# A change to a kernel

A Trainium2 kernel in Tile for eight cores. Each change is traced through the code before it is run; then its result is given, and at the end why.

## The inputs

From the reference program:

~~~python
kernel_name = 'mk_adj_preln_d1_adj_r2_3ef6f4'
~~~

The reference program's inputs, by name, type and shape, before any split over the cores:

~~~text
x: bfloat16 [2048, 512]
adj: bfloat16 [2048, 2048]
L0_gnn_W1: bfloat16 [512, 64]
L0_gnn_W2: bfloat16 [64, 64]
L0_gnn_W3: bfloat16 [512, 64]
L0_gnn_U1_0: bfloat16 [512, 512]
L0_gnn_U1_1: bfloat16 [512, 512]
L0_gnn_U2_0: bfloat16 [512, 512]
L0_gnn_U2_1: bfloat16 [512, 512]
L0_gnn_gamma: bfloat16 [512]
L0_gnn_beta: bfloat16 [512]
~~~

## The kernel

This version passes the check below.

~~~python
import math
from concourse import mybir
from concourse.libnrt import PhysicalAddress, get_dma_mask_from_physical, logical_to_physical_core_id
from concourse.masks import make_identity
F32 = mybir.dt.float32
BF16 = mybir.dt.bfloat16
ALU = mybir.AluOpType
ACTF = mybir.ActivationFunctionType
AX = mybir.AxisListType
N = 2048
D = 512
DA = 64
EPS = 1e-5
NIT = 10
NE = 7
ND = 1408
NC = 1536
FLOOR = 0.0999 / N
KW = 130
GROUPS = [list(range(8))]
def input_shard_spec():
    rows = (("core_a", "core_b", "hbm"), None)
    return {"x": rows, "adj": rows}
def kernel(tc, ins, outs):
    nc = tc.nc
    x, adj, out = ins["x"], ins["adj"], outs[0]
    V, S, G, T = nc.vector, nc.scalar, nc.gpsimd, nc.tensor
    SYNC = mybir.DependencyInfo(mybir.DependencyClass.Sync, mybir.DependencyReason.DATA)
    E = mybir.EngineType
    with (
        tc.sbuf_pool(name="const", bufs=1) as cp,
        tc.sbuf_pool(name="work", bufs=2) as wp,
        tc.sbuf_pool(name="tiny", bufs=4) as tp,
        tc.psum_pool(name="psL", bufs=3) as psL,
        tc.psum_pool(name="psT", bufs=2) as psT,
        tc.manual_schedule(engines={E.PE, E.DVE, E.Activation, E.Pool}),
    ):
        def acc_tile(shape):
            return psL.tile(shape, F32, name="pl")
        def tr_tile(shape, dt=BF16):
            return psT.tile(shape, dt, name="pt")
        S.preload_act_table_set("natural_log_exp_and_others")
        warm_src = cp.tile([128, 512], BF16, name="warm_src")
        V.memset(warm_src[:], 0.0)
        x_sb = cp.tile([128, 2, D], BF16, name="x_sb")
        for t in range(2):
            nc.sync.dma_start(out=x_sb[:, t, :], in_=x[t * 128 : (t + 1) * 128, :])
        W1 = cp.tile([128, 4, DA], BF16, name="W1")
        WKQ = cp.tile([128, 4, 2 * DA], BF16, name="WKQ")
        W2 = cp.tile([DA, DA], BF16, name="W2")
        nc.sync.dma_start(out=WKQ[:, :, :DA], in_=ins["L0_gnn_W3"][:, :].rearrange("(k p) m -> p k m", p=128))
        nc.sync.dma_start(out=W1[:], in_=ins["L0_gnn_W1"][:, :].rearrange("(k p) m -> p k m", p=128))
        nc.sync.dma_start(out=W2[:], in_=ins["L0_gnn_W2"][:, :])
        adj_sb = cp.tile([128, 2, N], BF16, name="adj_sb")
        for t in range(2):
            nc.sync.dma_start(out=adj_sb[:, t, :], in_=adj[t * 128 : (t + 1) * 128, :])
        gam = cp.tile([128, D], BF16, name="gam")
        bet = cp.tile([128, D], BF16, name="bet")
        ident = cp.tile([128, 128], BF16, name="ident")
        make_identity(nc, ident[:])
        eps_t = cp.tile([128, 1], F32, name="eps_t")
        G.memset(eps_t[:], EPS)
        ones = cp.tile([128, 128], BF16, name="ones")
        G.memset(ones[:], 1.0)
        oF = [[cp.tile([128, m, D], BF16, name="oF%d%d" % (t, m)) for m in (3, 4)] for t in range(2)]
        for o in oF[0] + oF[1]:
            G.memset(o[:], 0.0)
        def warm(src, count, wid=512):
            if count < 1:
                return
            pt = acc_tile([128, 512])
            for _ in range(count):
                T.matmul(pt[:, :wid], lhsT=src[:, :128], rhs=src[:, :wid], start=True, stop=True)
        def copy(eng, dst, src):
            if eng == "v":
                V.tensor_copy(out=dst, in_=src)
            else:
                S.activation(out=dst, in_=src, func=ACTF.Copy)
        def gather(dst, src, pat):
            with tc.collective(replica_groups=GROUPS, shared_outs=[dst], sems=1) as cc:
                (recv,) = cc.sems
                inc = cc.remote_dma_broadcast_einops(dst, src, remote_sem=recv, repeat=pat)
                cc.wait_inc(recv, inc, acquire=[dst])
        def rstd_of(mv, tag):
            rstd = wp.tile([128, 1], F32, name="rstd_" + tag)
            S.activation(out=rstd[:], in_=mv[:, 1:2], func=ACTF.Ln, bias=eps_t[:], scale=1.0)
            S.activation(out=rstd[:], in_=rstd[:], func=ACTF.Exp, scale=-0.5)
            return rstd
        warm(warm_src, 9)
        h = cp.tile([128, 2, D], BF16, name="h")
        hT = cp.tile([128, 4, 256], BF16, name="hT")
        w1t = cp.tile([DA, 4, 128], BF16, name="w1t")
        def bn(src, tag):
            st = wp.tile([128, 6], F32, name="st_" + tag)
            V.bn_stats(out=st[:], in_=src)
            return st
        def aggr(st, tag):
            mv = wp.tile([128, 2], F32, name="mv_" + tag)
            V.bn_aggr(out=mv[:], in_=st[:])
            return mv
        mv0 = aggr(bn(x_sb[:, 0, :], "a"), "a")
        mv1 = aggr(bn(x_sb[:, 1, :], "a"), "a")
        rstd0 = rstd_of(mv0, "a")
        rstd1 = rstd_of(mv1, "a")
        hn = wp.tile([128, D], BF16, name="hn")
        V.tensor_scalar(out=hn[:], in0=x_sb[:, 0, :], scalar1=mv0[:, 0:1], scalar2=rstd0[:], op0=ALU.subtract, op1=ALU.mult)
        nmr = wp.tile([128, 1], F32, name="nmr")
        V.tensor_scalar(out=nmr[:], in0=mv1[:, 0:1], scalar1=rstd1[:], scalar2=-1.0, op0=ALU.mult, op1=ALU.mult)
        V.tensor_scalar(out=h[:, 0, :], in0=hn[:], scalar1=0.0, scalar2=None, op0=ALU.max)
        S.activation(out=h[:, 1, :], in_=x_sb[:, 1, :], func=ACTF.Relu, scale=rstd1[:], bias=nmr[:])
        pw = tr_tile([DA, 4, 128])
        for k in range(4):
            T.transpose(pw[:, k, :], W1[:, k, :], ident[:])
        copy("v", w1t[:], pw[:])
        def transp(src2, dst, t):
            pt = tr_tile([128, 4, 128])
            for k in range(4):
                T.transpose(pt[:, k, :], src2[:, t, k * 128 : (k + 1) * 128], ident[:])
            return lambda eng: copy(eng, dst[:, :, t * 128 : (t + 1) * 128], pt[:])
        def proj(lo, eng):
            dst = cp.tile([DA, 256], BF16, name="pj%d" % lo)
            pk = acc_tile([DA, 256])
            for k in range(4):
                T.matmul(pk[:], lhsT=WKQ[:, k, lo : lo + DA], rhs=hT[:, k, :], start=(k == 0), stop=(k == 3))
            copy(eng, dst[:], pk[:])
            return dst
        adjT = cp.tile([128, 16, 256], BF16, name="adjT")
        def adj_block(t, b, eng):
            pt = tr_tile([128, 4, 128])
            for k in range(4):
                j = b * 4 + k
                T.transpose(pt[:, k, :], adj_sb[:, t, j * 128 : (j + 1) * 128], ident[:])
            copy(eng, adjT[:, b * 4 : b * 4 + 4, t * 128 : (t + 1) * 128], pt[:])
        warm(warm_src, 1)
        transp(h, hT, 0)("v")
        pw2 = acc_tile([128, 4, DA])
        for k in range(4):
            T.matmul(pw2[:, k, :], lhsT=w1t[:, k, :], rhs=W2[:], start=True, stop=True)
        copy("v", WKQ[:, :, DA:], pw2[:])
        transp(h, hT, 1)("s")
        kt = cp.tile([DA, 2, 128], BF16, name="kt")
        KT0 = [cp.tile([DA, 8, 128], BF16, name="KT0%d" % t) for t in range(2)]
        def key(t):
            pk = acc_tile([DA, 128])
            for k in range(4):
                T.matmul(pk[:], lhsT=WKQ[:, k, :DA], rhs=hT[:, k, t * 128 : (t + 1) * 128], start=(k == 0), stop=(k == 3))
            copy("v", kt[:, t, :], pk[:])
        hF = cp.tile([128, 16, D], BF16, name="hF")
        kqF = cp.tile([128, 16, KW], BF16, name="kqF")
        shared = [KT0[0][:], KT0[1][:], hF[:], kqF[:]]
        first_cc = tc.collective(replica_groups=GROUPS, shared_outs=shared, sems=4)
        cc = first_cc.__enter__()
        def share(i, src, pat):
            inc = cc.remote_dma_broadcast_einops(shared[i], src, remote_sem=cc.sems[i], repeat=pat)
            cc.wait_inc(cc.sems[i], inc, acquire=[shared[i]])
        key(0)
        share(0, kt[:, 0, :], "R p f -> S p R f")
        adj_block(0, 0, "s")
        key(1)
        share(1, kt[:, 1, :], "R p f -> S p R f")
        share(2, h[:], "R p t d -> S p (R t) d")
        adj_block(0, 1, "s")
        qt = proj(DA, "v")
        adj_block(0, 2, "v")
        adj_block(0, 3, "s")
        kq = cp.tile([128, 2, KW], BF16, name="kq")
        G.memset(kq[:], 1.0)
        lnf = cp.tile([128, 2], F32, name="lnf")
        G.memset(lnf[:, 0:1], 0.5 * math.log(FLOOR))
        G.memset(lnf[:, 1:2], math.log(FLOOR))
        tab = cp.tile([128, 2, NIT + 1], F32, name="tab")
        for n in range(NIT):
            G.memset(tab[:, 0, n : n + 1], 0.5 ** (n + 1))
            G.memset(tab[:, 1, n : n + 1], -(0.5 ** (n + 1)))
        G.memset(tab[:, 0, NIT : NIT + 1], 0.5 ** NIT)
        G.memset(tab[:, 1, NIT : NIT + 1], 0.0)
        def rows_kq(t, e):
            pk = tr_tile([128, 128], F32)
            for k in range(4):
                T.matmul(pk[:], lhsT=hT[:, k, t * 128 : (t + 1) * 128], rhs=WKQ[:, k, :], start=(k == 0), stop=(k == 3))
            copy(e, kq[:, t, :128], pk[:])
        def half_logits(qt, t, rhs):
            pl = acc_tile([128, 1024])
            for b in range(2):
                T.matmul(pl[:, b * 512 : (b + 1) * 512], lhsT=qt[:, t * 128 : (t + 1) * 128], rhs=rhs(b), start=True, stop=True)
            return pl
        class Row:
            def __init__(self, key, whole=False):
                self.whole = whole
                self.P = cp.tile([128, N], BF16, name="P" + key[1])
                self.mx = wp.tile([128, 2], F32, name="mx")
                self.f = wp.tile([128, 1], F32, name="f")
                self.nm = [None, None]
                self.ss = wp.tile([128, 2], F32, name="ss")
                self.stot = wp.tile([128, 1], F32, name="stot")
                self.w = wp.tile([128, 1], F32, name="w")
                self.fac = wp.tile([128, 2, NIT + 1], F32, name="fac")
                self.df = wp.tile([128, NIT + 1], F32, name="df")
                self.th = wp.tile([128, 1], F32, name="th")
                self.lim = wp.tile([128, 1], F32, name="lim")
                self.half = [None, None]
            def max(self, c):
                r = V.reduce_max(out=self.mx[:, c : c + 1], in_=self.half[c][:], axis=AX.X)
                if self.whole and not c:
                    return r
                self.nm[c] = wp.tile([128, 1], F32, name="nm%d" % c)
                return V.tensor_scalar(out=self.nm[c][:], in0=self.mx[:, c : c + 1], scalar1=self.mx[:, 0:1], scalar2=-1.0, op0=ALU.max, op1=ALU.mult)
            def exp(self, c):
                if c and not self.whole:
                    S.activation(out=self.f[:], in_=self.mx[:, 0:1], func=ACTF.Exp, bias=self.nm[1][:], scale=1.0)
                S.activation(out=self.P[:, c * 1024 : (c + 1) * 1024], in_=self.half[c][:], func=ACTF.Exp,
                             bias=self.nm[1 if self.whole else c][:], scale=1.0, accum_out=self.ss[:, c : c + 1])
            def rescale(self):
                V.tensor_scalar(out=self.P[:, :1024], in0=self.P[:, :1024], scalar1=self.f[:], scalar2=None, op0=ALU.mult)
            def start(self):
                scale = 1.0 if self.whole else self.f[:]
                S.activation(out=self.w[:], in_=self.ss[:, 0:1], func=ACTF.Ln, scale=scale, bias=self.ss[:, 1:2])
                S.activation(out=self.th[:], in_=self.w[:], func=ACTF.Exp, scale=0.5, bias=lnf[:, 0:1])
            def factors(self):
                S.activation(out=self.w[:], in_=self.w[:], func=ACTF.Identity, scale=1.0, bias=lnf[:, 1:2])
                S.activation(out=self.fac[:], in_=tab[:], func=ACTF.Exp, scale=self.w[:])
            def limits(self):
                if self.whole:
                    G.tensor_tensor(out=self.stot[:], in0=self.ss[:, 0:1], in1=self.ss[:, 1:2], op=ALU.add)
                else:
                    G.tensor_scalar(out=self.stot[:], in0=self.ss[:, 0:1], scalar1=self.f[:], scalar2=self.ss[:, 1:2], op0=ALU.mult, op1=ALU.add)
                G.tensor_scalar(out=self.lim[:], in0=self.stot[:], scalar1=0.1, scalar2=None, op0=ALU.mult)
                G.tensor_tensor(out=self.df[:], in0=self.fac[:, 1, :], in1=self.fac[:, 0, :], op=ALU.subtract)
            def act(self, nd=ND):
                self.nd = nd
                self.rl = tp.tile([128, 1], F32, name="rl")
                self.sg = tp.tile([128, 1], F32, name="sg")
                ja = wp.tile([128, N - 1280], BF16, name="ja")
                jb = wp.tile([128, N - 1280], BF16, name="jb")
                S.activation(out=jb[:, : N - nd], in_=self.P[:, nd:], func=ACTF.Sign, bias=self.th[:], scale=-1.0, accum_out=self.sg[:])
                S.activation(out=ja[:, : N - nd], in_=self.P[:, nd:], func=ACTF.Relu, bias=self.th[:], scale=-1.0, accum_out=self.rl[:])
                u = tp.tile([128, 1], F32, name="u")
                G.tensor_scalar(out=u[:], in0=self.sg[:], scalar1=float(N - nd), scalar2=self.th[:], op0=ALU.add, op1=ALU.mult)
                self.u2 = tp.tile([128, 1], F32, name="u2")
                G.tensor_scalar(out=self.u2[:], in0=u[:], scalar1=-0.5, scalar2=self.lim[:], op0=ALU.mult, op1=ALU.add)
            def dve(self, cols):
                jv = wp.tile([128, N], BF16, name="jv")
                self.dr = tp.tile([128, 1], F32, name="dr")
                V.scalar_tensor_tensor(out=jv[:, :cols], in0=self.P[:, :cols], scalar=self.th[:], in1=self.P[:, :cols],
                                       op0=ALU.is_lt, op1=ALU.mult, accum_out=self.dr[:])
            def act_count(self, keep=False):
                self.sg = tp.tile([128, 1], F32, name="sg")
                self.room = tp.tile([128, 1], F32, name="room")
                self.jb = jb = cp.tile([128, 512], BF16, name="jw%d" % keep) if keep else wp.tile([128, N - 1280], BF16, name="jb")
                S.activation(out=jb[:, : N - NC], in_=self.P[:, NC:], func=ACTF.Sign, bias=self.th[:], scale=-1.0, accum_out=self.sg[:])
            def act_room(self):
                S.activation(out=self.room[:], in_=self.sg[:], func=ACTF.Identity, bias=self.goal[:], scale=-0.5)
            def dve_sum(self, op, dst):
                jv = wp.tile([128, N], BF16, name="jv")
                V.tensor_scalar(out=jv[:, :NC], in0=self.P[:, :NC], scalar1=self.th[:], scalar2=None, op0=op, op1=ALU.add, accum_out=dst[:])
            def turn(self, n):
                col = lambda name: tp.tile([128, 1], F32, name=name)
                c1, ld, m1 = col("c1"), col("ld"), col("m1")
                self.act(NC)
                self.dve_sum(ALU.is_lt, c1)
                V.tensor_scalar(out=ld[:], in0=c1[:], scalar1=-float(NC), scalar2=self.th[:], op0=ALU.add, op1=ALU.mult)
                self.dve_sum(ALU.min, m1)
                yield
                sg, room = self.sg, col("room")
                G.tensor_scalar(out=room[:], in0=self.rl[:], scalar1=ld[:], scalar2=self.u2[:], op0=ALU.subtract, op1=ALU.add)
                self.dr = m1
                self.upd(n, room)
                s, g, rt = col("s"), col("g"), col("rt")
                self.goal = col("goal")
                yield
                V.tensor_scalar(out=g[:], in0=sg[:], scalar1=0.5, scalar2=c1[:], op0=ALU.mult, op1=ALU.add)
                V.tensor_tensor(out=s[:], in0=room[:], in1=m1[:], op=ALU.subtract)
                yield
                V.reciprocal(out=rt[:], in_=self.th[:])
                V.tensor_scalar(out=self.goal[:], in0=s[:], scalar1=rt[:], scalar2=g[:], op0=ALU.mult, op1=ALU.add)
            def count(self):
                self.dr = tp.tile([128, 1], F32, name="dr")
                self.dve_sum(ALU.is_lt, self.dr)
            def slack(self):
                u3 = tp.tile([128, 1], F32, name="u3")
                G.tensor_tensor(out=u3[:], in0=self.u2[:], in1=self.rl[:], op=ALU.add)
                return u3
            def upd(self, n, room, eng=G):
                q = tp.tile([128, 1], F32, name="q")
                eng.tensor_scalar(out=q[:], in0=self.dr[:], scalar1=room[:], scalar2=self.df[:, n + 1 : n + 2], op0=ALU.is_le, op1=ALU.mult)
                eng.tensor_scalar(out=self.th[:], in0=q[:], scalar1=self.fac[:, 0, n + 1 : n + 2], scalar2=self.th[:], op0=ALU.add, op1=ALU.mult)
        class Filler:
            def __init__(self, gen):
                self.gen, self.pend, self.cols = gen(self), [], ND
            def later(self, d, fn, cols=ND):
                p = [d, fn, cols]
                self.pend.append(p)
                return p
            def done(self, p):
                while any(p is o for o in self.pend):
                    yield 1
            def slot(self):
                for p in self.pend:
                    p[0] -= 1
                due = [p for p in self.pend if p[0] <= 0]
                self.pend = [p for p in self.pend if p[0] > 0]
                self.cols = max([p[2] for p in due], key=lambda c: abs(c - ND), default=ND)
                for p in due:
                    p[1]()
                if self.gen is not None and next(self.gen, 0) == 0:
                    self.gen = None
            def flush(self):
                while self.gen is not None or self.pend:
                    self.slot()
        def step(r, n, fill=None, hot=False, acted=False):
            nd = fill.cols if fill is not None else ND
            if n < NE - 1:
                if not acted:
                    r.act(nd)
                r.dve(nd)
                r.upd(n, r.slack())
            elif n < NE:
                r.rest = r.turn(n)
                next(r.rest)
                next(r.rest)
            else:
                r.act_count(hot)
                if n == NE:
                    next(r.rest)
                    if r.whole:
                        next(r.rest, None)
                r.count()
                if n == NE and not r.whole:
                    next(r.rest, None)
                r.act_room()
                if r.whole or n < NIT - 1:
                    r.upd(n, r.room)
            if fill is not None:
                fill.slot()
                if hot:
                    warm(r.jb, hot)
        def search(rows, fill, level):
            a, b = rows
            a.dve(N)
            a.upd(0, a.lim, V)
            b.start()
            a.act(1728)
            b.factors()
            fill.cols = 1728
            step(a, 1, fill, acted=True)
            b.limits()
            fill.cols = 1536
            for n in range(NIT - 1):
                if n == NIT - 2:
                    level(True)
                step(b, n, fill)
                if n + 2 < NIT:
                    step(a, n + 2, fill, 9 if n + 4 == NIT else 0)
            fill.flush()
        def mm(po, AT, t, X, at, js, first=0, last=15):
            for j in js:
                T.matmul(po, lhsT=AT[:, j, t * 128 : (t + 1) * 128], rhs=X[:, at(j), :], start=(j == first), stop=(j == last))
        def halves(b, ca, cb, heat, first, own):
            ca.compare(0)
            ca.compare(1)
            ca.product(0)
            step(b, NIT - 1)
            ca.product(1)
            warm(warm_src, heat)
            cb.level()
            ca.compare(2)
            ca.compare(3)
            ca.product(2)
            ca.product(3)
            warm(warm_src, heat - 1)
            cb.spread()
            own()
            cb.compare(0)
            cb.compare(1)
            cb.product(0)
            first()
            cb.compare(2)
            cb.product(1)
            cb.compare(3)
            cb.product(2)
            cb.product(3)
        class Cut:
            def __init__(self, r, AT, t, po, X, sums=None):
                self.ms = {}
                self.r, self.AT, self.t, self.po, self.X, self.sums = r, AT, t, po, X, sums
            def level(self, decide=False):
                r = self.r
                self.pt = pt = tr_tile([128, 128], F32)
                dg = [wp.tile([128, 128], BF16, name="dg%d" % i) for i in range(1 + decide)]
                if decide:
                    two = [wp.tile([128, 128], BF16, name="two%d" % i) for i in range(2)]
                    V.tensor_scalar(out=two[0][:], in0=ident[:], scalar1=r.th[:], scalar2=None, op0=ALU.mult)
                    V.tensor_scalar(out=two[1][:], in0=ident[:], scalar1=r.th[:], scalar2=r.fac[:, 0, NIT : NIT + 1], op0=ALU.mult, op1=ALU.mult)
                    for i, op in enumerate((ALU.is_le, ALU.is_gt)):
                        V.scalar_tensor_tensor(out=dg[i][:], in0=r.dr[:].to_broadcast([128, 128]), scalar=r.room[:], in1=two[i][:], op0=op, op1=ALU.mult)
                else:
                    S.activation(out=dg[0][:], in_=ident[:], func=ACTF.Copy, scale=r.th[:])
                for i, d in enumerate(dg):
                    T.matmul(pt[:], lhsT=ones[:], rhs=d[:], start=(i == 0), stop=(i == decide))
                if decide:
                    warm(warm_src, 3)
            def spread(self, eng="s"):
                self.thb = wp.tile([128, 128], BF16, name="thb")
                copy(eng, self.thb[:], self.pt[:])
            def part(self, c):
                return self.AT[:, c * 4 : c * 4 + 4, self.t * 128 : (self.t + 1) * 128]
            def compare(self, c):
                self.ms[c] = wp.tile([128, 4, 128], BF16, name="m")
                V.tensor_tensor(out=self.ms[c][:], in0=self.part(c), in1=self.thb[:].unsqueeze(1).to_broadcast([128, 4, 128]), op=ALU.is_ge)
            def product(self, c):
                V.tensor_tensor(out=self.part(c), in0=self.ms[c][:], in1=self.part(c), op=ALU.mult)
                self.mul(c)
            def mul(self, c):
                mm(self.po, self.AT, self.t, self.X, at1, range(4 * c, 4 * c + 4))
                if self.sums is not None:
                    for j in range(4 * c, 4 * c + 4):
                        T.matmul(self.sums, lhsT=self.AT[:, j, self.t * 128 : (self.t + 1) * 128], rhs=ones[:, 0:1], start=(j == 0), stop=(j == 15))
        at0 = lambda j: j
        at1 = lambda j: (j % 8) * 2 + j // 8
        def prep(r, early=None):
            a, b = r
            a.exp(1)
            a.rescale()
            a.start()
            a.factors()
            a.limits()
            last = b.max(1)
            if early is not None:
                early()
            b.exp(0)
            b.exp(1)
            return last
        ra, rb = Row("00"), Row("01", True)
        k0 = lambda t: (lambda b: KT0[t][:, 4 * b : 4 * b + 4, :])
        ra.half[0] = half_logits(qt, 0, k0(0))
        adj_block(1, 0, "s")
        adj_block(1, 1, "s")
        ra.half[1] = half_logits(qt, 0, k0(1))
        rb.half[0] = half_logits(qt, 1, k0(0))
        adj_block(1, 2, "s")
        ra.max(0)
        ra.exp(0)
        rows_kq(0, "s")
        rows_kq(1, "s")
        share(3, kq[:], "R p t d -> S p (R t) d")
        first_cc.__exit__(None, None, None)
        ra.max(1)
        rb.max(0)
        rb.half[1] = half_logits(qt, 1, k0(1))
        def more():
            adj_block(1, 3, "s")
        first = prep((ra, rb), more)
        U = {}
        late = []
        for nm in ("U1_1", "U2_1", "U1_0", "U2_0"):
            U[nm] = cp.tile([128, 4, D], BF16, name=nm)
            late.append(nc.sync.dma_start(out=U[nm][:], in_=ins["L0_gnn_" + nm][:, :].rearrange("(k p) m -> p k m", p=128)))
        late.append(nc.sync.dma_start(out=gam[:], in_=ins["L0_gnn_gamma"][:].unsqueeze(0).to_broadcast([128, D])))
        late.append(nc.sync.dma_start(out=bet[:], in_=ins["L0_gnn_beta"][:].unsqueeze(0).to_broadcast([128, D])))
        for i in late:
            tc.add_manual_dep(i.ins, first.ins.name, SYNC, reason="keep the queues free for the key exchange")
        rs = cp.tile([128, 2], F32, name="rs")
        rsum = cp.tile([128, 2], F32, name="rsum")
        Xf1 = cp.tile([128, 2, D], BF16, name="Xf1")
        Xf1T = cp.tile([128, 4, 256], BF16, name="Xf1T")
        wv = cp.tile([128, 2, D], BF16, name="wv")
        wF = cp.tile([128, 16, D], BF16, name="wF")
        def scaled(dst, po, sc):
            return lambda: S.activation(out=dst, in_=po[:], func=ACTF.Copy, scale=sc)
        def adj_mm(Xown, Xfull, t, per):
            po = acc_tile([128, D])
            T.matmul(po[:], lhsT=ident[:], rhs=Xown[:, t, :], start=True, stop=False)
            for j in range(0, 16, per):
                mm(po[:], adjT, t, Xfull, at0, range(j, min(16, j + per)), first=-1)
                yield 1
            return po
        def proj_mm(po, XT, t, Wt, first=True, last=True):
            for k in range(4):
                T.matmul(po[:], lhsT=XT[:, k, t * 128 : (t + 1) * 128], rhs=Wt[:, k, :], start=(first and k == 0), stop=(last and k == 3))
        def fill0(f):
            pr = acc_tile([128, 2])
            for t in range(2):
                for j in range(16):
                    T.matmul(pr[:, t : t + 1], lhsT=adjT[:, j, t * 128 : (t + 1) * 128], rhs=ones[:, 0:1], start=(j == 0), stop=(j == 15))
            def norm():
                V.tensor_scalar(out=rsum[:], in0=pr[:], scalar1=1.0, scalar2=1e-12, op0=ALU.add, op1=ALU.max)
                V.reciprocal(out=rs[:], in_=rsum[:])
            f.later(2, norm)
            yield 1
            got = []
            for t in range(2):
                po = yield from adj_mm(h, hF, t, 8)
                got.append(f.later(2, lambda po=po, t=t: copy("s", Xf1[:, t, :], po[:]), 1536))
            turned = []
            for t in range(2):
                yield from f.done(got[t])
                e = transp(Xf1, Xf1T, t)
                turned.append(f.later(2, lambda e=e: e("v"), 1344))
                yield 1
            for t in range(2):
                yield from f.done(turned[t])
                po = acc_tile([128, D])
                proj_mm(po, Xf1T, t, U["U1_1"])
                sent = f.later(2, scaled(wv[:, t, :], po, rs[:, t : t + 1]), 1568)
                yield 1
            yield from f.done(sent)
            gather(wF[:], wv[:], "R p t d -> S p (R t) d")
        AT0 = cp.tile([128, 16, 256], BF16, name="AT")
        nc.sync.dma_start_transpose(out=AT0[:, :, 0:128], in_=ra.P[:])
        nc.sync.dma_start_transpose(out=AT0[:, :, 128:256], in_=rb.P[:])
        f0 = Filler(fill0)
        pk = [acc_tile([128, KW]), None]
        cut = [Cut(r, AT0, t, pk[t] and pk[t][:], kqF) for t, r in enumerate((ra, rb))]
        search((ra, rb), f0, cut[0].level)
        cut[0].spread()
        kt1 = cp.tile([DA, 2, 128], BF16, name="kt1")
        qt1 = cp.tile([DA, 256], BF16, name="qt1")
        KT1 = [cp.tile([DA, 8, 128], BF16, name="KT1%d" % t) for t in range(2)]
        rows0 = (ra, rb)
        ra, rb = Row("10"), Row("11", True)
        ri0 = [cp.tile([128, 1], F32, name="ri0%d" % t) for t in range(2)]
        kq1 = [cp.tile([128, 128], BF16, name="kq1%d" % t) for t in range(2)]
        xb = cp.tile([128, 2, D], F32, name="xb")
        def kq_cols(t, e):
            pt = tr_tile([DA, 2, 128])
            T.transpose(pt[:, 0, :], kq1[t][:, :DA], ident[:])
            T.transpose(pt[:, 1, :], kq1[t][:, DA:], ident[:])
            copy(e, kt1[:, t, :], pt[:, 0, :])
            copy("s", qt1[:, t * 128 : (t + 1) * 128], pt[:, 1, :])
            gather(KT1[t][:], kt1[:, t, :], "R p f -> S p R f")
        def scale_kq(t):
            V.reciprocal(out=ri0[t][:], in_=pk[t][:, 128:129])
            V.tensor_scalar(out=kq1[t][:], in0=pk[t][:, :128], scalar1=ri0[t][:], scalar2=None, op0=ALU.mult)
        k1 = lambda t: (lambda b: KT1[t][:, 4 * b : 4 * b + 4, :])
        px = [None, None]
        def second():
            pk[1] = acc_tile([128, KW])
            cut[1].po = pk[1][:]
        def exchange():
            scale_kq(0)
            kq_cols(0, "s")
        halves(rows0[1], cut[0], cut[1], 6, exchange, second)
        ra.half[0] = half_logits(qt1, 0, k1(0))
        scale_kq(1)
        ra.max(0)
        kq_cols(1, "s")
        ra.exp(0)
        up = [cp.tile([128, 1], F32, name="up%d" % t) for t in range(2)]
        di = [[cp.tile([128, 128], BF16, name="di%d%d" % (t, i)) for i in range(2)] for t in range(2)]
        for t in range(2):
            d = wp.tile([128, 128], F32, name="d")
            G.tensor_scalar(out=d[:], in0=ident[:], scalar1=rsum[:, t : t + 1], scalar2=None, op0=ALU.mult)
            G.tensor_copy(out=di[t][0][:], in_=d[:])
            G.tensor_tensor(out=di[t][1][:], in0=d[:], in1=di[t][0][:], op=ALU.subtract)
            G.tensor_tensor(out=up[t][:], in0=ri0[t][:], in1=rsum[:, t : t + 1], op=ALU.mult)
        for t in range(2):
            G.tensor_tensor(out=xb[:, t, :], in0=x_sb[:, t, :], in1=bet[:], op=ALU.add)
        rb.half[0] = half_logits(qt1, 1, k1(0))
        rb.max(0)
        px[0] = tr_tile([128, D], F32)
        mm(px[0][:], AT0, 0, hF, at1, range(0, 1))
        ra.half[1] = half_logits(qt1, 0, k1(1))
        ra.max(1)
        rb.half[1] = half_logits(qt1, 1, k1(1))
        mm(px[0][:], AT0, 0, hF, at1, range(1, 16))
        prep((ra, rb))
        px[1] = tr_tile([128, D], F32)
        mm(px[1][:], AT0, 1, hF, at1, range(16))
        base = cp.tile([128, 2, D], F32, name="base")
        vv = cp.tile([128, 2, D], BF16, name="vv")
        vF = cp.tile([128, 16, D], BF16, name="vF")
        Xa1 = cp.tile([128, 2, D], BF16, name="Xa1")
        Xa1T = cp.tile([128, 4, 256], BF16, name="Xa1T")
        def fill1(f):
            def own(po, t):
                for i in range(2):
                    T.matmul(po[:], lhsT=di[t][i][:], rhs=h[:, t, :], start=(i == 0), stop=False)
                proj_mm(po, Xf1T, t, U["U1_0"], first=False, last=False)
                proj_mm(po, Xa1T, t, U["U2_0"], first=False, last=False)
                T.matmul(po[:], lhsT=ident[:], rhs=wv[:, t, :], start=False, stop=False)
            turned = []
            for t in range(2):
                scaled(Xa1[:, t, :], px[t], up[t][:])()
                e = transp(Xa1, Xa1T, t)
                turned.append(f.later(1, lambda e=e: e("v"), 1344))
                yield 1
            for t in range(2):
                yield from f.done(turned[t])
                po = acc_tile([128, D])
                proj_mm(po, Xa1T, t, U["U2_1"])
                sent = f.later(2, scaled(vv[:, t, :], po, rs[:, t : t + 1]), 1568)
                yield 1
            for t in range(2):
                po = acc_tile([128, D])
                own(po, t)
                yield 1
                if t == 0:
                    yield from f.done(sent)
                    gather(vF[:], vv[:], "R p t d -> S p (R t) d")
                for j in range(0, 16, 8):
                    mm(po[:], adjT, t, wF, at0, range(j, j + 8), first=-1)
                    yield 1
                f.later(2, scaled(base[:, t, :], po, rs[:, t : t + 1]), 1568)
        AT1 = cp.tile([128, 16, 256], BF16, name="AT")
        nc.sync.dma_start_transpose(out=AT1[:, :, 0:128], in_=ra.P[:])
        nc.sync.dma_start_transpose(out=AT1[:, :, 128:256], in_=rb.P[:])
        f1 = Filler(fill1)
        cut = [Cut(r, AT1, t, None, vF) for t, r in enumerate((ra, rb))]
        search((ra, rb), f1, cut[0].level)
        cut[0].spread()
        def to_root(cc, t, src):
            for arm in tc.SwitchCoreId([E.Pool], n=128):
                rank = arm.logical % 8
                phys = [logical_to_physical_core_id(arm.logical - rank + r, arm.node_id_4) for r in range(8)]
                mask = [get_dma_mask_from_physical(phys[r], phys[0]) for r in range(8)]
                if rank:
                    root = PhysicalAddress.from_phys(phys[0], node_id=arm.node_id_4)
                    cc.remote_dma(oF[t][rank > 3][:, (rank - 1) % 3 if rank < 4 else rank - 4, :], src[:], remote_sem=cc.sems[2 * t + (rank > 3)], pid=root.pnc, routing_id=root.rid, dma_engine_mask=mask[rank])
                else:
                    cc.wait_entry_barrier(synchronizes=[o[:] for o in oF[t]])
                    for g in range(2):
                        sl = slice(1, 4) if g == 0 else slice(4, 8)
                        cc.wait_inc(cc.sems[2 * t + g], sum(bin(m).count("1") for m in mask[sl]), acquire=[oF[t][g][:]])
        both = [acc_tile([128, 2, D]) for t in range(2)]
        po = [p[:, 0, :] for p in both]
        sums = [p[:, 1, 0:1] for p in both]
        ri1 = [cp.tile([128, 1], F32, name="ri1%d" % t) for t in range(2)]
        for t in range(2):
            cut[t].po, cut[t].sums = po[t], sums[t]
        halves(rb, cut[0], cut[1], 0, lambda: None, lambda: None)
        with tc.collective(replica_groups=GROUPS, shared_outs=[o[:] for p in oF for o in p], sems=4) as cc:
            for t in range(2):
                y = wp.tile([128, D], F32, name="y")
                V.reciprocal(out=ri1[t][:], in_=sums[t])
                V.scalar_tensor_tensor(out=y[:], in0=po[t], scalar=ri1[t][:], in1=base[:, t, :], op0=ALU.mult, op1=ALU.add)
                mv = aggr(bn(y[:], "b"), "b")
                rstd = rstd_of(mv, "b")
                V.scalar_tensor_tensor(out=y[:], in0=y[:], scalar=mv[:, 0:1], in1=gam[:], op0=ALU.subtract, op1=ALU.mult)
                o_sb = cp.tile([128, D], BF16, name="o%d" % t)
                V.scalar_tensor_tensor(out=o_sb[:], in0=y[:], scalar=rstd[:], in1=xb[:, t, :], op0=ALU.mult, op1=ALU.add)
                to_root(cc, t, o_sb)
                rows = out[:, :].rearrange("(r t p) d -> p t r d", t=2, p=128)[:, t]
                nc.scalar.dma_start(out=rows[:, 0], in_=o_sb[:])
                nc.sync.dma_start(out=rows[:, 1:4], in_=oF[t][0][:])
                nc.sync.dma_start(out=rows[:, 4:], in_=oF[t][1][:])
~~~

## The check

Each version is built for the chip and then run in the instruction-level simulator with its race detector on. The run must end, and the outputs must be finite and agree with the reference within bounds. A version can fail by a data race, a semaphore race, a deadlock, NaN or inf, wrong values, a read of memory that it has not written, or a refusal by the build. The simulator fills memory that was never written with NaN and refuses most reads of bytes that still belong to an earlier tile. Tile gives a tile its slot at its first write; tiles of one tag take their slots in the order in which the code first writes them, while other ready work may be reordered; a deadlock over slots is found when the kernel is built.

## Change 1, to the kernel above

~~~diff
--- before.py
+++ after.py
@@ -185,8 +185,8 @@
                 T.matmul(pl[:, b * 512 : (b + 1) * 512], lhsT=qt[:, t * 128 : (t + 1) * 128], rhs=rhs(b), start=True, stop=True)
             return pl
         class Row:
-            def __init__(self, key, whole=False):
-                self.whole = whole
+            def __init__(self, key):
+                self.lead = key[1] == "0"
                 self.P = cp.tile([128, N], BF16, name="P" + key[1])
                 self.mx = wp.tile([128, 2], F32, name="mx")
                 self.f = wp.tile([128, 1], F32, name="f")
@@ -201,29 +201,23 @@
                 self.half = [None, None]
             def max(self, c):
                 r = V.reduce_max(out=self.mx[:, c : c + 1], in_=self.half[c][:], axis=AX.X)
-                if self.whole and not c:
-                    return r
                 self.nm[c] = wp.tile([128, 1], F32, name="nm%d" % c)
                 return V.tensor_scalar(out=self.nm[c][:], in0=self.mx[:, c : c + 1], scalar1=self.mx[:, 0:1], scalar2=-1.0, op0=ALU.max, op1=ALU.mult)
             def exp(self, c):
-                if c and not self.whole:
-                    S.activation(out=self.f[:], in_=self.mx[:, 0:1], func=ACTF.Exp, bias=self.nm[1][:], scale=1.0)
                 S.activation(out=self.P[:, c * 1024 : (c + 1) * 1024], in_=self.half[c][:], func=ACTF.Exp,
-                             bias=self.nm[1 if self.whole else c][:], scale=1.0, accum_out=self.ss[:, c : c + 1])
+                             bias=self.nm[c][:], scale=1.0, accum_out=self.ss[:, c : c + 1])
+            def factor(self):
+                S.activation(out=self.f[:], in_=self.mx[:, 0:1], func=ACTF.Exp, bias=self.nm[1][:], scale=1.0)
             def rescale(self):
                 V.tensor_scalar(out=self.P[:, :1024], in0=self.P[:, :1024], scalar1=self.f[:], scalar2=None, op0=ALU.mult)
             def start(self):
-                scale = 1.0 if self.whole else self.f[:]
-                S.activation(out=self.w[:], in_=self.ss[:, 0:1], func=ACTF.Ln, scale=scale, bias=self.ss[:, 1:2])
+                S.activation(out=self.w[:], in_=self.ss[:, 0:1], func=ACTF.Ln, scale=self.f[:], bias=self.ss[:, 1:2])
                 S.activation(out=self.th[:], in_=self.w[:], func=ACTF.Exp, scale=0.5, bias=lnf[:, 0:1])
             def factors(self):
                 S.activation(out=self.w[:], in_=self.w[:], func=ACTF.Identity, scale=1.0, bias=lnf[:, 1:2])
                 S.activation(out=self.fac[:], in_=tab[:], func=ACTF.Exp, scale=self.w[:])
             def limits(self):
-                if self.whole:
-                    G.tensor_tensor(out=self.stot[:], in0=self.ss[:, 0:1], in1=self.ss[:, 1:2], op=ALU.add)
-                else:
-                    G.tensor_scalar(out=self.stot[:], in0=self.ss[:, 0:1], scalar1=self.f[:], scalar2=self.ss[:, 1:2], op0=ALU.mult, op1=ALU.add)
+                G.tensor_scalar(out=self.stot[:], in0=self.ss[:, 0:1], scalar1=self.f[:], scalar2=self.ss[:, 1:2], op0=ALU.mult, op1=ALU.add)
                 G.tensor_scalar(out=self.lim[:], in0=self.stot[:], scalar1=0.1, scalar2=None, op0=ALU.mult)
                 G.tensor_tensor(out=self.df[:], in0=self.fac[:, 1, :], in1=self.fac[:, 0, :], op=ALU.subtract)
             def act(self, nd=ND):
@@ -322,13 +316,11 @@
                 r.act_count(hot)
                 if n == NE:
                     next(r.rest)
-                    if r.whole:
-                        next(r.rest, None)
                 r.count()
-                if n == NE and not r.whole:
+                if n == NE:
                     next(r.rest, None)
                 r.act_room()
-                if r.whole or n < NIT - 1:
+                if not r.lead or n < NIT - 1:
                     r.upd(n, r.room)
             if fill is not None:
                 fill.slot()
@@ -336,34 +328,32 @@
                     warm(r.jb, hot)
         def search(rows, fill, level):
             a, b = rows
+            a.factors()
+            a.limits()
             a.dve(N)
-            a.upd(0, a.lim, V)
+            a.upd(0, a.lim)
             b.start()
-            a.act(1728)
             b.factors()
-            fill.cols = 1728
-            step(a, 1, fill, acted=True)
             b.limits()
-            fill.cols = 1536
-            for n in range(NIT - 1):
-                if n == NIT - 2:
+            fill.cols = ND
+            step(b, 0, fill)
+            for n in range(1, NIT):
+                step(a, n, fill, 9 if n == NIT - 2 else 0)
+                if n == NIT - 1:
                     level(True)
                 step(b, n, fill)
-                if n + 2 < NIT:
-                    step(a, n + 2, fill, 9 if n + 4 == NIT else 0)
             fill.flush()
         def mm(po, AT, t, X, at, js, first=0, last=15):
             for j in js:
                 T.matmul(po, lhsT=AT[:, j, t * 128 : (t + 1) * 128], rhs=X[:, at(j), :], start=(j == first), stop=(j == last))
-        def halves(b, ca, cb, heat, first, own):
+        def halves(ca, cb, heat, first, own):
             ca.compare(0)
             ca.compare(1)
             ca.product(0)
-            step(b, NIT - 1)
+            ca.compare(2)
             ca.product(1)
             warm(warm_src, heat)
             cb.level()
-            ca.compare(2)
             ca.compare(3)
             ca.product(2)
             ca.product(3)
@@ -419,18 +409,22 @@
         at1 = lambda j: (j % 8) * 2 + j // 8
         def prep(r, early=None):
             a, b = r
+            if early is None:
+                b.exp(0)
+            a.factor()
             a.exp(1)
+            last = b.max(1)
             a.rescale()
+            if early is not None:
+                b.exp(0)
+            b.factor()
             a.start()
-            a.factors()
-            a.limits()
-            last = b.max(1)
+            b.rescale()
             if early is not None:
                 early()
-            b.exp(0)
             b.exp(1)
             return last
-        ra, rb = Row("00"), Row("01", True)
+        ra, rb = Row("00"), Row("01")
         k0 = lambda t: (lambda b: KT0[t][:, 4 * b : 4 * b + 4, :])
         ra.half[0] = half_logits(qt, 0, k0(0))
         adj_block(1, 0, "s")
@@ -517,7 +511,7 @@
         qt1 = cp.tile([DA, 256], BF16, name="qt1")
         KT1 = [cp.tile([DA, 8, 128], BF16, name="KT1%d" % t) for t in range(2)]
         rows0 = (ra, rb)
-        ra, rb = Row("10"), Row("11", True)
+        ra, rb = Row("10"), Row("11")
         ri0 = [cp.tile([128, 1], F32, name="ri0%d" % t) for t in range(2)]
         kq1 = [cp.tile([128, 128], BF16, name="kq1%d" % t) for t in range(2)]
         xb = cp.tile([128, 2, D], F32, name="xb")
@@ -539,7 +533,7 @@
         def exchange():
             scale_kq(0)
             kq_cols(0, "s")
-        halves(rows0[1], cut[0], cut[1], 6, exchange, second)
+        halves(cut[0], cut[1], 6, exchange, second)
         ra.half[0] = half_logits(qt1, 0, k1(0))
         scale_kq(1)
         ra.max(0)
@@ -627,7 +621,7 @@
         ri1 = [cp.tile([128, 1], F32, name="ri1%d" % t) for t in range(2)]
         for t in range(2):
             cut[t].po, cut[t].sums = po[t], sums[t]
-        halves(rb, cut[0], cut[1], 0, lambda: None, lambda: None)
+        halves(cut[0], cut[1], 0, lambda: None, lambda: None)
         with tc.collective(replica_groups=GROUPS, shared_outs=[o[:] for p in oF for o in p], sems=4) as cc:
             for t in range(2):
                 y = wp.tile([128, D], F32, name="y")
~~~

### Trace

1. Hunks in order.
 - `Row.__init__`: `whole` goes and `lead = key[1] == "0"` comes.
 - `max`/`exp`/`factor`/`start`/`limits`: both rows now use a running maximum. Tiles `nm0`, `nm1`, `f`, `ss`, `w`, `stot`.
 - `step`: the `whole` branches go, and the last `upd` is gated on `lead`.
 - `search`: `a.factors()` and `a.limits()` move in. The first `upd` goes to Pool. The interleave changes from (b n, a n+2) to (a n, b n), and b's step 9 moves in.
 - `halves`: argument `b` and its step go, and `compare(2)` moves earlier. Tag `m`.
 - `prep`: reordered, with `b.factor` and `b.rescale` added.
 - Call sites lose `True` and `rb`.

2. Names. Keys are "00", "01", "10", "11", so `key[1]` gives lead for `ra` only. The printed code has no remaining `self.whole` or `r.whole`: `max`, `exp`, `start`, `limits` and `step` are all edited. Both `halves` calls pass five arguments to `halves(ca, cb, heat, first, own)`.

3. Does row b have `nm[0]` before `b.exp(0)`? `rb.max(0)` is issued before `prep` in both layers. With the early return removed it writes `nm0` = -max(mx0, mx0) = -mx0. `b.factor` reads `nm[1]` = -max(mx1, mx0), written by `last = b.max(1)` earlier in code. Row a's `a.factor` reads `nm[1]` from `ra.max(1)`, issued before `prep` in both layers. f = exp(mx0 - max) ≤ 1, so it is finite.

4. The algebra of row b. P's first half carries exp(l - mx0), and `b.rescale` multiplies it by f. `ss[:,0]` stays unscaled, and `start` takes Ln(ss0·f + ss1). `limits` computes ss0·f + ss1 for `stot`. The result is the same quantity as before, with one more bf16 rounding in half the row. `b.start` comes in `search`, after `b.exp(1)` has written `ss[:,1]`. `a.start` follows `a.exp(1)`. No column is read unwritten.

5. Could the in-order queues wait on each other in `prep`?
 - Layer 0, ACT: a.factor, a.exp(1), b.exp(0), b.factor, a.start, adj copy, b.exp(1).
 - Layer 0, DVE: b.max(1), a.rescale, b.rescale.
 - b.factor needs b.max(1), which needs `rb.half[1]` on PE. That is the fourth `pl` tile with three slots, and needs `ra.half[0]` freed by `ra.exp(0)`, already issued.
 - a.rescale needs a.factor, first on ACT. b.rescale needs b.exp(0) and b.factor, neither of which needs a.rescale.
 - Layer 1 puts b.exp(0) first, and it needs only `rb.max(0)`. No cycle.
 - `first.ins` is the `tensor_scalar` returned by `max(1)`, so `add_manual_dep` still has an instruction.

6. Do the transposing DMAs see final P? They are coded after `prep`, so after `b.rescale` and `b.exp(1)`. Tile makes them wait on those writes. Later accesses of P only read. In layer 1, `P0` and `P1` (one buffer each) are first written after all layer-0 reads are in the code, since b's step 9 is now inside `search`.

7. `search` start. `a.factors` (ACT) uses `w` from `a.start`; `a.limits` (Pool) uses `f`, `ss`, `fac`. Then `a.dve(N)` writes `dr`, and `a.upd(0, a.lim)` on Pool reads `dr`, `lim`, `df[:,1]` and `fac[:,0,1]`, all in SBUF. The Trainium skill bars GpSimd from PSUM, and none of these operands is there. Pool already runs the same `upd` in later steps. `b.limits` queues behind it on Pool and needs only ACT results.

8. Trips.
 - step(b,0): nd = 1408, so 640 columns of the 768 in `ja`. Later cols of 1344, 1536 and 1568 leave 704 at most.
 - Middle, n = 6: `turn` runs for a, then b. At n = 7 `act_count` makes a new `sg` while `turn` holds its local one.
 - Live `sg` then: at most a6, b6, a7, which fit the four slots. a6 and b6 are read by `g` in each row's own step 7, before a8 is first written. `room` follows the same pattern.
 - For b, the final `next(r.rest, None)` now follows `count`. `goal` is still written before `act_room` reads it, and `th` is unchanged until `upd`.
 - n = 9: a skips `upd`, leaving `dr` and `room` for `level(True)`, called straight after. b does `upd(9)` with column 10 of 11.
 - Together a updates at 0 to 8 plus the decision in `level`, and b at 0 to 9, the same counts as before.

9. Filler slots: b0 is 1, a_n is 2n, b_n is 2n+1, 19 in all.
 - fill0 hand run: `pr` slot 1, `norm` 3, `adj_mm` 2–5, copies 6 and 8, `Xf1T` copies 8 and 10, `wv` 11 and 12, gather at 12.
 - fill1: px evacuated at 1 and 2, `vv` at 5 and 6, gather at 6, `base` at 10 and 13. At slot 5 the live `pl` tiles are two `vv` products and one own, three slots; slot 8's next own tile comes after both `vv` scales.
 - Both finish before `level` takes a `pt` slot and before the hot warm at slot 16. `pk[0]` is created early but first written in `halves`.

10. PSUM at fill1's start: px[0] and px[1] hold both `pt` slots. Slot 1 issues the scale of px[0] before `transp`, which frees one. The scale needs only `up[0]`, written long before.

11. `halves`, tag `m`, two slots: compare 0, 1, product 0, compare 2 (slot of 0 is free), product 1, compare 3 (slot of 1 is free), products 2, 3. All run on DVE in order, and Tile adds the waits on each reuse. `cb.level` reads `b.th` after `upd(9)`, a Pool write that Tile tracks. The diagonal tile `dg0` has two buffers. `po` groups have one `start` per chain and their own banks, untouched by the move.

12. Reused two-buffer tags across layers: `f` is now written by four rows. The third write (layer 1, a) needs layer 0 a's last read in `limits`, long past. `nm0` likewise ends at `exp(0)`. `th` of layer 0 a ends at `level`, and b's at `cb.level`, both before layer 1's `start`. These tags already existed, so space does not grow.

13. Weighing. No cycle, unwritten read or illegal operand was found. The riskiest new access is the in-place `b.rescale` of P beside its transposing DMA and `b.exp(0)`; the code order of `prep` before `dma_start_transpose(... in_=rb.P[:])`, with Tile's dependency tracking, closes it. A residual risk is the extra bf16 rounding in row b near the threshold, which row a already carries. The forecast is a pass.

Verdict before the run: it passes the check (chance of passing: 90 in 100).

### Result

The version passed the check.

## Why change 1 passed

A near version read memory that it had not written, or went out of bounds:

~~~text
concourse.bass_interp.WorkerFailure: Worker process crashed during simulation: 1 (exit code 1), 2 (exit code 1), 3 (exit code 1), 4 (exit code 1), 5 (exit code 1), 6 (exit code 1), 7 (exit code 1), 8 (exit code 1)
Worker 1 raised RuntimeError: Attempt to read data for sbuf tensor lim_299 (id: 51) accessed memory that's uninitialized
(The other workers' errors are in this exception's `raised`, and on stderr.)
~~~

From that version to this one:

~~~diff
--- before.py
+++ after.py
@@ -329,9 +329,9 @@
         def search(rows, fill, level):
             a, b = rows
+            a.factors()
+            a.limits()
             a.dve(N)
             a.upd(0, a.lim)
             b.start()
-            a.factors()
-            a.limits()
             b.factors()
             b.limits()
~~~

The weakest place is the head of `search`. Change 1 takes `a.factors()` and `a.limits()` out of `prep`, which had issued both before `search` ran; there they kept the passing kernel's `a.upd(0, a.lim, V)` safe. The new `a.upd(0, a.lim)` reads `lim` as `room`, `df[:, 1:2]` and `fac[:, 0, 1:2]`. The only writers are `factors` (`fac`) and `limits` (`lim`, `df`). In this version both lines stand first in `search`, so Tile records each write before the read and makes the reader wait.

The near version differs only in that pair, placed after `a.upd(0, a.lim)` and `b.start()`. At the first call, in layer 0, no instruction had yet written row a's `lim`, so no dependency could be recorded. The message names `lim_299` as uninitialized sbuf, and the named workers, 1 to 8, crashed. The reading instruction is not printed; likely it is the first `tensor_scalar` of `upd`, which takes `room[:]` as scalar. The rule comes from the check as stated (unwritten memory may as a rule not be read) and from the code order; Tile orders a read only behind writes already issued.

For row b, `b.factors()` and `b.limits()` precede `step(b, 0, fill)` in both versions.

On a chip. No chip run of this version is shown, and a pass in the simulator leaves that open.

The trace in hindsight. The forecast was right. Step 7 decided it: it puts `a.factors` and `a.limits` before `a.upd(0, a.lim)` and lists the operands that read their results, which is exactly the order the near version breaks. Step 13 ranked another access, "the in-place `b.rescale` of P", as riskiest; that is a choice, not a wrong fact. The recount of the filler slots (19, `wv` at 11 and 12, `base` at 10 and 13), the `ja` widths (640, 704 of 768) and the update counts agrees with the code. The result settles the doubt about one more bf16 rounding in row b: the values stay within the check's bounds.

To carry over. When the calls that compute a loop's limits and step factors move from a preparation routine into the loop's head, list what the first update reads and check that each writer stands above it in issue order.
